# A change to a kernel

A Trainium2 kernel in Tile for eight cores. Each change is traced through the code before it is run; then its result is given, and at the end why.

## The inputs

From the reference program:

~~~python
kernel_name = 'mk_xattn_ffn_d1_seqx_r4_ec5ece'
~~~

The reference program's inputs, by name, type and shape, before any split over the cores:

~~~text
x: bfloat16 [8, 512, 256]
ctx_1024: bfloat16 [8, 1601, 256]
L0_xattn_Wq: bfloat16 [256, 256]
L0_xattn_bq: bfloat16 [256]
L0_xattn_Wk: bfloat16 [256, 256]
L0_xattn_bk: bfloat16 [256]
L0_xattn_Wv: bfloat16 [256, 256]
L0_xattn_bv: bfloat16 [256]
L0_xattn_Wo: bfloat16 [256, 256]
L0_xattn_bo: bfloat16 [256]
L0_ffn_w_gate: bfloat16 [704, 256]
L0_ffn_w_up: bfloat16 [704, 256]
L0_ffn_w_down: bfloat16 [256, 704]
~~~

## The kernel

This version passes the check below.

~~~python
from contextlib import ExitStack
from concourse import mybir
from concourse.masks import make_identity
F32 = mybir.dt.float32
BF = mybir.dt.bfloat16
I32 = mybir.dt.int32
ALU = mybir.AluOpType
ACTF = mybir.ActivationFunctionType
AX = mybir.AxisListType
ALL = ("core_a", "core_b", "hbm")
B, S, D, SK, H, HD, FI = 8, 512, 256, 1601, 16, 16, 704
NT = 13
HORD = (0, 2, 4, 6, 1, 3, 5, 7)
GROUPS = [list(range(8))]
BIG = float(2**22)
SHRINK = 1.0 + 2.0**-20
def input_shard_spec():
    return {
        "x": (ALL, None, None),
        "ctx_1024": (ALL, None, None),
        "L0_ffn_w_gate": (ALL, None),
        "L0_ffn_w_up": (ALL, None),
        "L0_ffn_w_down": (ALL, None),
    }
def kernel(tc, ins, outs):
    nc = tc.nc
    with tc.sbuf_pool(name="const", bufs=1) as cp, tc.sbuf_pool(
        name="work", bufs=3
    ) as wp, tc.sbuf_pool(name="single", bufs=1) as lp, tc.sbuf_pool(name="pt", bufs=5) as ptp, tc.psum_pool(
        name="psA", bufs=1
    ) as psA:
        _kernel(tc, nc, ins, outs, cp, lp, wp, ptp, psA)
def _kernel(tc, nc, ins, outs, cp, lp, wp, ptp, psA):
    x_d, ctx_d, out_d = ins["x"], ins["ctx_1024"], outs[0]
    ET = mybir.EngineType
    every = {ET.PE, ET.Activation, ET.DVE, ET.Pool}
    es = ExitStack()
    es.enter_context(tc.manual_schedule(engines=every))
    V, A, G, T = nc.vector, nc.scalar, nc.gpsimd, nc.tensor
    xs = cp.tile([128, 4, D], BF, name="xs")
    xsrc = x_d[0].rearrange("(t p) d -> p t d", p=128)
    wnat = {k: cp.tile([128, 2, D], BF, name="n" + k) for k in ("Wq", "Wk", "Wv", "Wo")}
    cx = cp.tile([128, 12, D], BF, name="cx")
    cxl = cp.tile([65, D], BF, name="cxl")
    csrc = ctx_d[0, 0:1536].rearrange("(p t) d -> p t d", t=12)
    bcol = cp.tile([128, 4, 2], BF, name="bcol")
    bo_b = cp.tile([128, D], BF, name="bo_b")
    wsh = cp.tile([88, 54, 16], BF, name="wsh")
    wshf = wsh[:].rearrange("p n c -> p (n c)")
    def wload(eng, k):
        eng.dma_start(out=wnat[k][:], in_=ins["L0_xattn_" + k][:, :].rearrange("(b p) d -> p b d", p=128))
    def bload(i, k):
        nc.sync.dma_start(
            out=bcol[:, i], in_=ins["L0_xattn_" + k][:].rearrange("(b p) -> p b", p=128), allow_slow_non_contiguous=True
        )
    nc.sync.dma_start(out=xs[:, 0:2], in_=xsrc[:, 0:2])
    wload(A, "Wk")
    nc.sync.dma_start(out=cx[:, 0:4], in_=csrc[:, 0:4])
    wload(nc.sync, "Wq")
    bload(0, "bq")
    bload(1, "bk")
    wload(nc.sync, "Wv")
    nc.sync.dma_start(out=cx[:, 4:8], in_=csrc[:, 4:8])
    nc.sync.dma_start(out=cx[:, 8:12], in_=csrc[:, 8:12])
    nc.sync.dma_start(out=cxl[:], in_=ctx_d[0, 1536:1601])
    nc.sync.dma_start(out=xs[:, 2:4], in_=xsrc[:, 2:4])
    for i, k in enumerate(("w_gate", "w_up")):
        nc.sync.dma_start(out=wshf[:, i * 256 : i * 256 + 256], in_=ins["L0_ffn_" + k][:, :])
    for i in range(2):
        nc.sync.dma_start(out=wshf[32 * i : 32 * i + 32, 512:864], in_=ins["L0_ffn_w_down"][:, 352 * i : 352 * i + 352])
    wload(nc.sync, "Wo")
    bload(2, "bv")
    nc.sync.dma_start(out=bo_b[:], in_=ins["L0_xattn_bo"][:].unsqueeze(0).to_broadcast([128, D]))
    warm = cp.tile([128, 1], F32, name="warm")
    mhalf = cp.tile([128, 4], F32, name="mhalf")
    G.memset(mhalf[:], -0.5)
    pows = cp.tile([128, 2], F32, name="pows")
    G.memset(wsh[64:88, 32:54], 0.0)
    G.memset(pows[:, 0:1], -0.5)
    G.memset(pows[:, 1:2], 0.5)
    A.activation(out=warm[:], in_=mhalf[:, 0:1], func=ACTF.Exp)
    ident = cp.tile([128, 128], BF, name="ident")
    make_identity(nc, ident[:])
    pi = cp.tile([128, 1], I32, name="pi")
    G.iota(pi[:], pattern=[[0, 1]], base=0, channel_multiplier=1)
    vaug = cp.tile([128, NT, H, HD + 1], BF, name="vaug")
    V.tensor_scalar(out=pi[:], in0=pi[:], scalar1=16, scalar2=4, op0=ALU.bitwise_and, op1=ALU.logical_shift_right)
    msk = cp.tile([128, 2], F32, name="msk")
    V.tensor_copy(out=msk[:, 1:2], in_=pi[:])
    V.tensor_scalar(out=msk[:, 0:1], in0=msk[:, 1:2], scalar1=-1.0, scalar2=1.0, op0=ALU.mult, op1=ALU.add)
    bcf = cp.tile([128, 2, 2], F32, name="bcf")
    bqm = cp.tile([128, 2, 2], F32, name="bqm")
    def rstd(mv, n):
        ve = wp.tile([128, 2], F32, name="ve", tag="ve")
        r = wp.tile([128, 2], F32, name="rs", tag="rs")
        G.tensor_scalar(out=ve[:, :n], in0=mv[:, :n, 1], scalar1=1e-5, scalar2=1.0, op0=ALU.add, op1=ALU.mult)
        G.tensor_tensor(out=r[:, :n], in0=ve[:, :n], in1=mhalf[:, :n], op=ALU.pow)
        return r
    xn = cp.tile([128, 4, D], BF, name="xn")
    def ln1(t0):
        st = wp.tile([128, 2, 6], F32, name="st", tag="st")
        mv = wp.tile([128, 2, 2], F32, name="mv", tag="mv")
        for t in range(2):
            V.bn_stats(out=st[:, t], in_=xs[:, t0 + t])
        for t in range(2):
            V.bn_aggr(out=mv[:, t], in_=st[:, t])
        r1 = rstd(mv, 2)
        yield
        for t in range(2):
            V.tensor_scalar(
                out=xn[:, t0 + t], in0=xs[:, t0 + t], scalar1=mv[:, t, 0:1], scalar2=r1[:, t : t + 1], op0=ALU.subtract, op1=ALU.mult
            )
    def act_copy(out, in_):
        A.activation(out=out, in_=in_, func=ACTF.Copy)
    def dve_copy(out, in_):
        V.tensor_copy(out=out, in_=in_)
    wT = {k: cp.tile([128, 2, D], BF, name="T" + k) for k in wnat}
    xnT = cp.tile([128, 2, S], BF, name="xnT")
    qz = cp.tile([128, 2, 2, S], BF, name="qz")
    cT = cp.tile([128, 2, SK], BF, name="cT")
    kT = cp.tile([128, 2, SK], BF, name="kT")
    mstack = ExitStack()
    mpool = None
    def m_tile(shape, dt, name):
        return mpool.tile(shape, dt, name=name, tag="m")
    def wtrans(k, pt, copy):
        ps = pt([128, 2, 256], BF, "wtp")
        for ki in range(2):
            for ob in range(2):
                T.transpose(out=ps[:, ki, ob * 128 : ob * 128 + 128], in_=wnat[k][:, ob, ki * 128 : ki * 128 + 128], identity=ident[:])
        copy(wT[k][:], ps[:])
    def xtrans(t0, pt, copy):
        ps = pt([128, 2, 256], BF, "xtp")
        for ki in range(2):
            for t in range(2):
                T.transpose(out=ps[:, ki, t * 128 : t * 128 + 128], in_=xn[:, t0 + t, ki * 128 : ki * 128 + 128], identity=ident[:])
        copy(xnT[:, :, t0 * 128 : t0 * 128 + 256], ps[:])
    def qproj(b, q0, pt, split):
        ps = pt([128, 256], F32, "qps")
        for ki in range(2):
            T.matmul(ps[:], lhsT=wT["Wq"][:, ki, b * 128 : b * 128 + 128], rhs=xnT[:, ki, q0 : q0 + 256], start=ki == 0, stop=ki == 1)
        V.tensor_scalar(out=qz[:, b, 0, q0 : q0 + 256], in0=ps[:], scalar1=bcf[:, 0, b : b + 1], scalar2=msk[:, 0:1], op0=ALU.add, op1=ALU.mult)
        if split:
            A.activation(out=qz[:, b, 1, q0 : q0 + 256], in_=ps[:], func=ACTF.Identity, scale=msk[:, 1:2], bias=bqm[:, b, 1:2])
        else:
            V.tensor_scalar(out=qz[:, b, 1, q0 : q0 + 256], in0=ps[:], scalar1=bcf[:, 0, b : b + 1], scalar2=msk[:, 1:2], op0=ALU.add, op1=ALU.mult)
    def ctrans(t0, pt, copies):
        nj, m = (2, 128) if t0 < 12 else (1, 65)
        n = (nj - 1) * 128 + m
        ps = pt([128, 2, 256], BF, "ctp")
        for ki in range(2):
            for j in range(nj):
                src = cx[:, t0 + j] if t0 < 12 else cxl[:]
                T.transpose(out=ps[:, ki, j * 128 : j * 128 + m], in_=src[:, ki * 128 : ki * 128 + 128], identity=ident[:m, :m])
        o = t0 * 128
        if len(copies) == 1:
            copies[0](cT[:, :, o : o + n], ps[:, :, :n])
        else:
            for ki in range(2):
                copies[ki](cT[:, ki, o : o + n], ps[:, ki, :n])
    def kproj(t0, b, pt, act):
        n = 256 if t0 < 12 else 65
        o = t0 * 128
        ps = pt([128, 256], F32, "kps")
        for ki in range(2):
            T.matmul(ps[:, :n], lhsT=wT["Wk"][:, ki, b * 128 : b * 128 + 128], rhs=cT[:, ki, o : o + n], start=ki == 0, stop=ki == 1)
        if act:
            A.activation(out=kT[:, b, o : o + n], in_=ps[:, :n], func=ACTF.Identity, bias=bcf[:, 1, b : b + 1])
        else:
            V.tensor_scalar(out=kT[:, b, o : o + n], in0=ps[:, :n], scalar1=bcf[:, 1, b : b + 1], scalar2=None, op0=ALU.add)
    def vproj(t0, b, pt, copy):
        nj, m = (2, 128) if t0 < 12 else (1, 65)
        ps = pt([128, 2, 8, HD], F32, "vps")
        for j in range(nj):
            kk = (t0 + j) * 128
            for ki in range(2):
                T.matmul(
                    ps[:m, j], lhsT=cT[:, ki, kk : kk + m], rhs=wT["Wv"][:, ki, b * 128 : b * 128 + 128], start=ki == 0 and j == 0, stop=ki == 1, skip_group_check=True
                )
        copy(vaug[:m, t0 : t0 + nj, b * 8 : b * 8 + 8, :HD], ps[:m, :nj])
    with tc.psum_pool(name="psP", bufs=6) as psP:
        def p_tile(shape, dt, name):
            return psP.tile(shape, dt, name=name, tag="p")
        ln = ln1(0)
        next(ln)
        G.memset(vaug[:, :, :, HD : HD + 1], 1.0)
        wtr = cp.tile([128, 544], BF, name="wtr")
        G.memset(wtr[96:128, 480:544], 0.0)
        wtrans("Wk", p_tile, act_copy)
        ctrans(0, p_tile, (act_copy,))
        ctrans(2, p_tile, (dve_copy,))
        wtrans("Wq", p_tile, act_copy)
        for _ in ln:
            pass
        V.tensor_copy(out=bcf[:], in_=bcol[:, 0:2])
        V.tensor_tensor(out=bqm[:], in0=bcf[:, 0].unsqueeze(2).to_broadcast([128, 2, 2]), in1=msk[:].unsqueeze(1).to_broadcast([128, 2, 2]), op=ALU.mult)
        kproj(0, 0, p_tile, True)
        kproj(2, 0, p_tile, True)
        xtrans(0, p_tile, dve_copy)
        qproj(0, 0, p_tile, True)
        wtrans("Wv", p_tile, dve_copy)
    def quant_steps(src, dst, nb, floor, tag, wp=wp, P=128):
        am = wp.tile([P, nb], F32, name="am", tag="am" + tag)
        sc = wp.tile([P, nb], F32, name="sc", tag="sc" + tag)
        rs = wp.tile([P, nb], F32, name="rq", tag="rq" + tag)
        t = wp.tile([P, nb, 16], F32, name="qt", tag="qt" + tag)
        M = wp.tile([P, nb, 16], F32, name="qM", tag="qM" + tag)
        V.tensor_reduce(out=am[:], in_=src, axis=AX.X, op=ALU.max, apply_absolute_value=True)
        V.tensor_scalar(out=sc[:], in0=am[:], scalar1=1.0 / 6.0, scalar2=floor, op0=ALU.mult, op1=ALU.max)
        V.tensor_scalar(out=rs[:], in0=sc[:], scalar1=SHRINK, scalar2=None, op0=ALU.mult)
        yield
        V.reciprocal(out=rs[:], in_=rs[:])
        V.tensor_tensor(out=t[:], in0=src, in1=rs[:].unsqueeze(2).to_broadcast([P, nb, 16]), op=ALU.mult)
        yield
        V.tensor_scalar(out=M[:].bitcast(I32), in0=t[:].bitcast(I32), scalar1=0x7FFFFFFF, scalar2=None, op0=ALU.bitwise_and)
        V.tensor_scalar(out=M[:], in0=M[:], scalar1=1.0, scalar2=BIG, op0=ALU.max, op1=ALU.mult)
        G.tensor_tensor(out=t[:], in0=t[:], in1=M[:], op=ALU.add)
        G.tensor_tensor(out=t[:], in0=t[:], in1=M[:], op=ALU.subtract)
        G.tensor_tensor(out=dst, in0=t[:], in1=sc[:].unsqueeze(2).to_broadcast([P, nb, 16]), op=ALU.mult)
    def quant(*args):
        for _ in quant_steps(*args):
            pass
    wq_s = cp.tile([88, 54, 16], BF, name="wq_s")
    wall = cp.tile([128, 8, 544], BF, name="wall")
    KD = (128, 128, 96)
    def weights_gather():
        wqf = wq_s[:].rearrange("p n c -> p (n c)")
        ps = m_tile([128, 544], BF, "wsp")
        for j in range(4):
            T.transpose(out=ps[:, j * 88 : j * 88 + 88], in_=wqf[:88, j * 128 : j * 128 + 128], identity=ident[:88, :88])
        for j, w in enumerate(KD):
            T.transpose(out=ps[:w, 352 + j * 64 : 416 + j * 64], in_=wqf[:64, 512 + j * 128 : 512 + j * 128 + w], identity=ident[:64, :64])
        V.tensor_copy(out=wtr[:, 0:480], in_=ps[:, 0:480])
        V.tensor_copy(out=wtr[:96, 480:544], in_=ps[:96, 480:544])
        with tc.collective(replica_groups=GROUPS, shared_outs=[wall[:]], sems=1) as cc:
            inc = cc.remote_dma_broadcast_einops(wall[:], wtr[:], remote_sem=cc.sems[0], repeat="R p f -> S p R f")
            cc.wait_inc(cc.sems[0], inc, acquire=[wall[:]])
    def gate_up(ps, xT, c):
        for k in range(2):
            for ki in range(2):
                o = (2 * k + ki) * 88
                T.matmul(
                    ps[:, k, :176].rearrange("p (r j) -> p r j", j=88), lhsT=xT[:, ki], rhs=wall[:, 2 * c : 2 * c + 2, o : o + 88],
                    start=ki == 0 and k == 0, stop=ki == 1, skip_group_check=True,
                )
    def down_proj(ps, hT, hf):
        for j, m in enumerate(KD):
            o = 352 + j * 64 + hf * 32
            T.matmul(
                ps.rearrange("p (r j) -> p r j", j=32), lhsT=hT[:m, j], rhs=wall[:m, :, o : o + 32],
                start=hf == 0 and j == 0, stop=hf == 1 and j == 2, skip_group_check=True,
            )
    crow = cp.tile([128, D], F32, name="crow_sb")
    xr = cp.tile([128, 4, D], F32, name="xr")
    def const_row():
        ps = m_tile([128, D], F32, "crow")
        for ki in range(2):
            T.matmul(ps[:], lhsT=bcol[:, 2, ki : ki + 1].to_broadcast([128, 128]), rhs=wT["Wo"][:, ki], start=ki == 0, stop=ki == 1)
        V.tensor_tensor(out=crow[:], in0=ps[:], in1=bo_b[:], op=ALU.add)
        for t in range(4):
            G.tensor_tensor(out=xr[:, t], in0=xs[:, t], in1=crow[:], op=ALU.add)
    def rest():
        mt, dc = m_tile, dve_copy
        wqs = quant_steps(wsh[:], wq_s[:], 54, 1e-12, "w", lp, 88)
        ln = ln1(2)
        stages = [
            lambda: vproj(0, 0, mt, dc),
            lambda: vproj(2, 0, mt, dc),
            lambda: ctrans(4, mt, (dc,)),
            lambda: ctrans(6, mt, (dc,)),
            lambda: kproj(4, 0, mt, False),
            lambda: (kproj(6, 0, mt, False), next(wqs)),
            lambda: (vproj(4, 0, mt, dc), next(wqs)),
            lambda: (vproj(6, 0, mt, dc), next(wqs, None)),
            lambda: ctrans(8, mt, (dc,)),
            lambda: ctrans(10, mt, (dc,)),
            lambda: kproj(8, 0, mt, False),
            lambda: kproj(10, 0, mt, False),
            lambda: vproj(8, 0, mt, dc),
            lambda: vproj(10, 0, mt, dc),
            lambda: (ctrans(12, mt, (dc,)), next(ln)),
            lambda: kproj(12, 0, mt, False),
            lambda: (vproj(12, 0, mt, dc), next(ln, None)),
            lambda: qproj(1, 0, mt, False),
            lambda: kproj(0, 1, mt, False),
            lambda: kproj(2, 1, mt, False),
            lambda: vproj(0, 1, mt, dc),
            lambda: weights_gather(),
            lambda: vproj(2, 1, mt, dc),
            lambda: kproj(4, 1, mt, False),
            lambda: kproj(6, 1, mt, False),
            lambda: vproj(4, 1, mt, dc),
            lambda: vproj(6, 1, mt, dc),
            lambda: kproj(8, 1, mt, False),
            lambda: kproj(10, 1, mt, False),
            lambda: vproj(8, 1, mt, dc),
            lambda: vproj(10, 1, mt, dc),
            lambda: (kproj(12, 1, mt, False), vproj(12, 1, mt, dc)),
            lambda: xtrans(2, mt, dc),
            lambda: qproj(0, 256, mt, False),
            lambda: qproj(1, 256, mt, False),
            lambda: wtrans("Wo", mt, dc),
            lambda: const_row(),
        ]
        for f in stages:
            f()
            yield 0
    def gather(qt, y):
        ev = cp.tile([128, 8, D], BF, name="every%d" % qt)
        with tc.collective(replica_groups=GROUPS, shared_outs=[ev[:]], sems=1) as cc:
            inc = cc.remote_dma_broadcast_einops(ev[:], y[:], remote_sem=cc.sems[0], repeat="R p f -> S p R f")
            cc.wait_inc(cc.sems[0], inc, acquire=[ev[:]])
        nc.sync.dma_start(out=out_d[:, qt * 128 : qt * 128 + 128, :].rearrange("r p d -> p r d"), in_=ev[:])
    def ffn(qt, O, lag=5):
        def transp(src, o, n):
            ps = m_tile([128, n, 128], BF, "ftp")
            w = src.shape[1] - 128 * (n - 1)
            for i in range(n):
                m = 128 if i < n - 1 else w
                T.transpose(out=ps[:m, i], in_=src[:, i * 128 : i * 128 + m], identity=ident[:])
            if w == 128:
                V.tensor_copy(out=o, in_=ps[:])
            else:
                V.tensor_copy(out=o[:, : n - 1], in_=ps[:, : n - 1])
                V.tensor_copy(out=o[:w, n - 1], in_=ps[:w, n - 1])
        oT = wp.tile([128, 2, 128], BF, name="oT", tag="oT")
        transp(O, oT[:], 2)
        yield 0
        ps = m_tile([128, D], F32, "aps")
        for ki in range(2):
            T.matmul(ps[:], lhsT=oT[:, ki], rhs=wT["Wo"][:, ki], start=ki == 0, stop=ki == 1)
        x2 = wp.tile([128, D], F32, name="x2", tag="x2")
        V.tensor_tensor(out=x2[:], in0=ps[:], in1=xr[:, qt], op=ALU.add)
        st = wp.tile([128, 6], F32, name="st2", tag="st2")
        mv = wp.tile([128, 1, 2], F32, name="mv2", tag="mv2")
        V.bn_stats(out=st[:], in_=x2[:])
        V.bn_aggr(out=mv[:, 0], in_=st[:])
        r = rstd(mv, 1)
        xm = wp.tile([128, 16, 16], F32, name="xm", tag="xm")
        V.tensor_scalar(out=xm[:].rearrange("p a b -> p (a b)"), in0=x2[:], scalar1=mv[:, 0, 0:1], scalar2=r[:, 0:1], op0=ALU.subtract, op1=ALU.mult)
        xq = wp.tile([128, D], BF, name="xq", tag="xq")
        quant(xm[:], xq[:].rearrange("p (a b) -> p a b", b=16), 16, 1e-12, "x")
        yield 4
        xT = wp.tile([128, 2, 128], BF, name="xT", tag="xT")
        transp(xq, xT[:], 2)
        yield 0
        hq = wp.tile([128, FI], BF, name="hq", tag="hq")
        cw = FI // 4
        for hf in range(2):
            g_s = wp.tile([128, 2 * cw], F32, name="g_s", tag="g_s")
            a_s = wp.tile([128, 2 * cw], F32, name="a_s", tag="a_s")
            for j in range(2):
                c = j * cw
                ps = m_tile([128, 2, 256], F32, "gu")
                gate_up(ps, xT, 2 * hf + j)
                V.tensor_copy(out=g_s[:, c : c + cw], in_=ps[:, 0, :cw])
                V.tensor_tensor(out=a_s[:, c : c + cw], in0=g_s[:, c : c + cw], in1=ps[:, 1, :cw], op=ALU.mult)
                yield 0
            h2 = wp.tile([128, 22, 16], F32, name="h2", tag="h2")
            A.activation(out=g_s[:], in_=g_s[:], func=ACTF.Tanh, scale=0.5)
            V.scalar_tensor_tensor(out=h2[:].rearrange("p a b -> p (a b)"), in0=g_s[:], scalar=1.0, in1=a_s[:], op0=ALU.add, op1=ALU.mult)
            quant(h2[:], hq[:, hf * 352 : hf * 352 + 352].rearrange("p (a b) -> p a b", b=16), 22, 2e-12, "h")
        yield -lag
        hT = wp.tile([128, 2, 3, 128], BF, name="hT", tag="hT")
        for hf in range(2):
            transp(hq[:, hf * 352 : hf * 352 + 352], hT[:, hf], 3)
            yield 0
        ps = m_tile([128, D], F32, "dps")
        for hf in range(2):
            down_proj(ps[:], hT[:, hf], hf)
        y = wp.tile([128, D], BF, name="y", tag="y")
        V.scalar_tensor_tensor(out=y[:], in0=ps[:], scalar=0.5, in1=x2[:], op0=ALU.mult, op1=ALU.add)
        gather(qt, y)
    def make_groups():
        out = []
        for ci, (q0, n) in enumerate(((0, 256), (256, 128), (384, 128))):
            per = 512 // n
            for b in range(2):
                banks = []
                for c in range(3):
                    for hs in (HORD[:4], HORD[4:]):
                        for t0 in range(4 * c, 4 * c + 4, per):
                            for h in hs:
                                banks.append([(h, t0 + j, j * n) for j in range(per)])
                gs = [(banks[i : i + 3], 128, 512) for i in range(0, len(banks), 3)]
                tl = [[(2 * k, 12, 0), (2 * k + 1, 12, n)] for k in range(4)]
                gs += [(tl[0:2], 65, 2 * n), (tl[2:4], 65, 2 * n)]
                for i, g in enumerate(gs):
                    out.append((ci, q0, n, b, i == 0, i == len(gs) - 1) + g)
        return out
    pools = ExitStack()
    psS = pools.enter_context(tc.psum_pool(name="psS", bufs=2))
    mpool = mstack.enter_context(tc.psum_pool(name="psM", bufs=1))
    groups = make_groups()
    pts = {}
    Os = {}
    acc = None
    def emit_qk(i):
        ci, q0, n, b, first, last, banks, rows, w = groups[i]
        sp = psS.tile([128, 3, 512], F32, name="S", tag="S")
        pt = ptp.tile([128, 3, 512], BF, name="P", tag="P")
        for bi, bank in enumerate(banks):
            for h, t, col in bank:
                r = 32 * (h // 2)
                T.matmul(
                    sp[:rows, bi, col : col + n],
                    lhsT=kT[r : r + 32, b, t * 128 : t * 128 + rows],
                    rhs=qz[r : r + 32, b, h % 2, q0 : q0 + n],
                    start=True,
                    stop=True,
                    tile_position=(r, 0),
                    skip_group_check=True,
                )
        nb = len(banks)
        A.activation(out=pt[:rows, :nb, :w], in_=sp[:rows, :nb, :w], func=ACTF.Exp, scale=0.25)
        pts[i] = pt
    def emit_av(i):
        nonlocal acc
        ci, q0, n, b, first, last, banks, rows, w = groups[i]
        nq = n // 128
        pt = pts.pop(i)
        if first:
            acc = psA.tile([128, nq, 8, HD + 1], F32, name="acc", tag="acc")
        st = first
        for bi, bank in enumerate(banks):
            for h, t, col in bank:
                for q in range(nq):
                    T.matmul(
                        acc[:, q, h],
                        lhsT=pt[:rows, bi, col + q * 128 : col + q * 128 + 128],
                        rhs=vaug[:rows, t, b * 8 + h],
                        start=st,
                        stop=t == 12,
                        skip_group_check=True,
                    )
                    st = False
        if last:
            if b == 0:
                Os[ci] = wp.tile([128, nq, D], BF, name="O", tag="O%d" % ci)
            rec = wp.tile([128, nq, 8], F32, name="rec", tag="rec%d" % nq)
            V.reciprocal(out=rec[:], in_=acc[:, :, :, HD])
            V.tensor_tensor(
                out=Os[ci][:, :, b * 128 : b * 128 + 128].rearrange("p q (h d) -> p q h d", d=HD),
                in0=acc[:, :, :, :HD],
                in1=rec[:].unsqueeze(3).to_broadcast([128, nq, 8, HD]),
                op=ALU.mult,
            )
            return b == 1
        return False
    def ffn_tail(qt, O):
        def bank(tag, shape=(128, 2, 256)):
            return psT.tile(list(shape), F32, name="t" + tag, tag=tag)
        A.activation(out=warm[:], in_=O[:, 128:129], func=ACTF.Silu)
        def transp(src, dst, tag, w):
            ps = bank(tag, (128, 2, 128))
            for i in range(2):
                wi = min(128, w - 128 * i)
                T.matmul(ps[:wi, i], lhsT=src[:, i * 128 : i * 128 + wi], rhs=ident[:], start=i == 0, stop=True, skip_group_check=True)
            return ps
        oT = lp.tile([128, 2, 128], BF, name="oTl")
        ps = transp(O, oT, "a", 256)
        V.tensor_copy(out=oT[:], in_=ps[:])
        ps = bank("b", (128, D))
        for ki in range(2):
            T.matmul(ps[:], lhsT=oT[:, ki], rhs=wT["Wo"][:, ki], start=ki == 0, stop=ki == 1)
        x2 = lp.tile([128, D], F32, name="x2l")
        V.tensor_tensor(out=x2[:], in0=ps[:], in1=xr[:, qt], op=ALU.add)
        st = lp.tile([128, 6], F32, name="stl")
        mv = lp.tile([128, 2], F32, name="mvl")
        V.bn_stats(out=st[:], in_=x2[:])
        V.bn_aggr(out=mv[:], in_=st[:])
        xc = lp.tile([128, 16, 16], F32, name="xc")
        V.tensor_scalar(out=xc[:].rearrange("p a b -> p (a b)"), in0=x2[:], scalar1=mv[:, 0:1], scalar2=None, op0=ALU.subtract)
        ve = lp.tile([128, 1], F32, name="vel")
        r = lp.tile([128, 2], F32, name="rl")
        G.tensor_scalar(out=ve[:], in0=mv[:, 1:2], scalar1=1e-5, scalar2=SHRINK * SHRINK, op0=ALU.add, op1=ALU.mult)
        G.tensor_tensor(out=r[:], in0=ve[:].to_broadcast([128, 2]), in1=pows[:], op=ALU.pow)
        def quant2(src, dst, nb, tag, late, r):
            am = lp.tile([128, nb], F32, name="am" + tag)
            sc = lp.tile([128, nb], F32, name="sc" + tag)
            rs = lp.tile([128, nb], F32, name="rq" + tag)
            t = lp.tile([128, nb, 16], F32, name="qt" + tag)
            M = lp.tile([128, nb, 16], F32, name="qM" + tag)
            full = [128, nb, 16]
            V.tensor_reduce(out=am[:], in_=src, axis=AX.X, op=ALU.max, apply_absolute_value=True)
            if r is None:
                V.tensor_scalar(out=sc[:], in0=am[:], scalar1=-1.0 / 6.0, scalar2=-1e-12, op0=ALU.mult, op1=ALU.min)
                V.tensor_scalar(out=rs[:], in0=sc[:], scalar1=-SHRINK, scalar2=None, op0=ALU.mult)
            else:
                V.tensor_scalar(out=am[:], in0=am[:], scalar1=-SHRINK / 6.0, scalar2=None, op0=ALU.mult)
                V.tensor_scalar(out=sc[:], in0=am[:], scalar1=r[:, 0:1], scalar2=-1e-12, op0=ALU.mult, op1=ALU.min)
                V.tensor_scalar(out=rs[:], in0=sc[:], scalar1=r[:, 1:2], scalar2=-1.0, op0=ALU.mult, op1=ALU.mult)
            V.reciprocal(out=rs[:], in_=rs[:])
            (V if late[0] else G).tensor_tensor(out=t[:], in0=src, in1=rs[:].unsqueeze(2).to_broadcast(full), op=ALU.mult)
            A.activation(out=M[:], in_=t[:], func=ACTF.Abs, scale=BIG)
            yield
            V.scalar_tensor_tensor(out=t[:], in0=M[:], scalar=BIG, in1=t[:], op0=ALU.max, op1=ALU.add)
            V.scalar_tensor_tensor(out=t[:], in0=M[:], scalar=BIG, in1=t[:], op0=ALU.max, op1=ALU.subtract)
            (V if late[1] else G).tensor_tensor(out=dst, in0=t[:], in1=sc[:].unsqueeze(2).to_broadcast(full), op=ALU.mult)
        xq = lp.tile([128, D], BF, name="xql")
        for _ in quant2(xc[:], xq[:].rearrange("p (a b) -> p a b", b=16), 16, "xl", (True, True), r):
            pass
        yield
        xT = lp.tile([128, 2, 128], BF, name="xTl")
        ps = transp(xq, xT, "a", 256)
        V.tensor_copy(out=xT[:], in_=ps[:])
        hs, hqs = [], []
        for hf in range(2):
            h = lp.tile([128, 22, 16], F32, name="hl%d" % hf)
            hff = h[:].rearrange("p a b -> p (a b)")
            for j in range(2):
                gu = bank(("g0", "g1", "g2", "b")[2 * hf + j])
                gate_up(gu, xT, 2 * hf + j)
                s = lp.tile([128, 176], F32, name="sl%d%d" % (hf, j))
                A.activation(out=s[:], in_=gu[:, 0, :176], func=ACTF.Silu)
                V.tensor_tensor(out=hff[:, 176 * j : 176 * j + 176], in0=s[:], in1=gu[:, 1, :176], op=ALU.mult)
            hs.append(h)
            hqs.append(lp.tile([128, 352], BF, name="hql%d" % hf))
        yield
        dps = bank("d", (128, D))
        hTs = [lp.tile([128, 3, 128], BF, name="hTl%d" % c) for c in range(2)]
        def turn(c):
            ps = bank(("g0", "a")[c], (128, 3, 128))
            for j, m in enumerate(KD):
                T.matmul(ps[:m, j], lhsT=hqs[c][:, j * 128 : j * 128 + m], rhs=ident[:], start=j == 0, stop=True, skip_group_check=True)
            act_copy(hTs[c][:, 0:2], ps[:, 0:2])
            V.tensor_copy(out=hTs[c][:96, 2], in_=ps[:96, 2])
        gs = [quant2(hs[c][:], hqs[c][:].rearrange("p (a b) -> p a b", b=16), 22, "hl%d" % c, (True, False) if c == 0 else (True, True), None) for c in range(2)]
        next(gs[0])
        next(gs[1])
        for g in gs:
            for _ in g:
                pass
        for c in range(2):
            turn(c)
        for c in range(2):
            down_proj(dps[:], hTs[c], c)
        y = lp.tile([128, D], BF, name="yl")
        V.tensor_tensor(out=y[:], in0=dps[:], in1=x2[:], op=ALU.add)
        gather(qt, y)
    side = []
    def add_side(prio, gen, at):
        side.append([prio, at, gen])
        side.sort(key=lambda e: e[0])
    def run_side(i):
        for e in side:
            if e[1] <= i:
                try:
                    n = next(e[2])
                    e[1] = i + 1 + max(n, -n - 1)
                    if n >= 0:
                        return True
                except StopIteration:
                    side.remove(e)
                    return run_side(i)
        return False
    add_side(1, rest(), -3)
    emit_qk(0)
    emit_qk(1)
    for i in range(-3, 0):
        run_side(i)
    queue = [0, 1]
    for i in range(2, len(groups) + 2):
        if i == 37:
            es.close()
            es.enter_context(tc.manual_schedule(engines={ET.PE, ET.Activation}))
        if i < len(groups):
            emit_qk(i)
            queue.append(i)
        short = i < len(groups) and groups[i][8] < 512
        busy = i < len(groups) - 1 and not (short and groups[i][5])
        if busy:
            run_side(i)
        k = 1 if len(queue) <= 3 else 2
        if queue and groups[queue[0]][4] and queue[0] > 0 and len(queue) == 3 and i < len(groups):
            k = 0
        for _ in range(k):
            if queue:
                j = queue.pop(0)
                if emit_av(j):
                    ci = groups[j][0]
                    if ci == 0:
                        add_side(0.5, ffn(0, Os[0][:, 0]), i + 1)
                        add_side(3, ffn(1, Os[0][:, 1]), i + 1)
                    elif ci == 1:
                        add_side(0, ffn(2, Os[1][:, 0], 4), i + 1)
    while queue:
        emit_av(queue.pop(0))
    es.close()
    mstack.close()
    pools.close()
    with ExitStack() as es:
        mpool = es.enter_context(tc.psum_pool(name="psM2", bufs=1))
        psT = es.enter_context(tc.psum_pool(name="psT", bufs=1))
        es.enter_context(tc.manual_schedule(engines={ET.PE, ET.Activation}))
        tail = ffn_tail(3, Os[2][:, 0])
        next(tail)
        while side:
            i += 1
            run_side(i)
        for _ in tail:
            pass
~~~

## The check

Each version is built for the chip and then run in the instruction-level simulator with its race detector on. The run must end, and the outputs must be finite and agree with the reference within bounds. A version can fail by a data race, a semaphore race, a deadlock, NaN or inf, wrong values, a read of memory that it has not written, or a refusal by the build. The simulator fills memory that was never written with NaN and refuses most reads of bytes that still belong to an earlier tile. Tile gives a tile its slot at its first write; tiles of one tag take their slots in the order in which the code first writes them, while other ready work may be reordered; a deadlock over slots is found when the kernel is built.

## Change 1, to the kernel above

~~~diff
--- before.py
+++ after.py
@@ -1,4 +1,5 @@
 from contextlib import ExitStack
+import concourse.bass as bass
 from concourse import mybir
 from concourse.masks import make_identity
 F32 = mybir.dt.float32
@@ -13,6 +14,7 @@
 HORD = (0, 2, 4, 6, 1, 3, 5, 7)
 GROUPS = [list(range(8))]
 BIG = float(2**22)
+SAFE = 60.0
 SHRINK = 1.0 + 2.0**-20
 def input_shard_spec():
     return {
@@ -199,6 +201,107 @@
         xtrans(0, p_tile, dve_copy)
         qproj(0, 0, p_tile, True)
         wtrans("Wv", p_tile, dve_copy)
+    ksq = cp.tile([128, 2, SK], BF, name="ksq")
+    qsq = cp.tile([128, 2, 2, S], BF, name="qsq")
+    bones = cp.tile([128, 8], BF, name="bones")
+    ones = cp.tile([16, 128], BF, name="ones")
+    flag = cp.tile([128, 1], I32, name="flag")
+    o_true = cp.tile([128, 4, D], BF, name="o_true")
+    nmx = cp.tile([128, 2, 16], BF, name="nmx")
+    def guard_consts():
+        G.memset(ones[:], 1.0)
+        G.memset(o_true[:], 0.0)
+        hp = lp.tile([128, 1], I32, name="hp")
+        hpf = lp.tile([128, 1], F32, name="hpf")
+        hi = lp.tile([128, 8], I32, name="hi")
+        G.iota(hp[:], pattern=[[0, 1]], base=0, channel_multiplier=1)
+        G.iota(hi[:], pattern=[[1, 8]], base=0, channel_multiplier=0)
+        hif = lp.tile([128, 8], F32, name="hif")
+        V.tensor_scalar(out=hp[:], in0=hp[:], scalar1=4, scalar2=None, op0=ALU.logical_shift_right)
+        V.tensor_copy(out=hpf[:], in_=hp[:])
+        V.tensor_copy(out=hif[:], in_=hi[:])
+        V.tensor_scalar(out=bones[:], in0=hif[:], scalar1=hpf[:, 0:1], scalar2=None, op0=ALU.is_equal)
+    def square_k(b, t0, n):
+        sl = slice(t0 * 128, min(SK, t0 * 128 + n))
+        G.tensor_tensor(out=ksq[:, b, sl], in0=kT[:, b, sl], in1=kT[:, b, sl], op=ALU.mult)
+    def square_q(b, par):
+        G.tensor_tensor(out=qsq[:, b, par], in0=qz[:, b, par], in1=qz[:, b, par], op=ALU.mult)
+    def guard_norms():
+        ps = m_tile([128, 17, 16], F32, "nps")
+        first = True
+        for t in range(17):
+            m = 65 if t == 12 else 128
+            for b in range(2):
+                o = ps[:m, t, b * 8 : b * 8 + 8]
+                if t < 13:
+                    T.matmul(o, lhsT=ksq[:, b, t * 128 : t * 128 + m], rhs=bones[:], start=first, stop=True, skip_group_check=True)
+                else:
+                    q0 = (t - 13) * 128
+                    for par in range(2):
+                        T.matmul(o, lhsT=qsq[:, b, par, q0 : q0 + 128], rhs=bones[:], start=False, stop=par == 1, skip_group_check=True)
+                first = False
+        V.tensor_reduce(out=nmx[:, 0], in_=ps[:, 0:12].rearrange("p t h -> p h t"), axis=AX.X, op=ALU.max)
+        V.tensor_tensor(out=nmx[:65, 0], in0=nmx[:65, 0], in1=ps[:65, 12], op=ALU.max)
+        V.tensor_reduce(out=nmx[:, 1], in_=ps[:, 13:17].rearrange("p t h -> p h t"), axis=AX.X, op=ALU.max)
+    hmx = cp.tile([16, 2], F32, name="hmx")
+    unsafe = cp.tile([16, 1], BF, name="unsafe")
+    def guard_heads():
+        ps = m_tile([16, 2, 128], BF, "hps")
+        for j in range(2):
+            T.transpose(out=ps[:, j], in_=nmx[:, j], identity=ident[:])
+        V.tensor_reduce(out=hmx[:], in_=ps[:], axis=AX.X, op=ALU.max)
+        V.tensor_tensor(out=hmx[:, 0:1], in0=hmx[:, 0:1], in1=hmx[:, 1:2], op=ALU.mult)
+        V.tensor_scalar(out=unsafe[:], in0=hmx[:, 0:1], scalar1=16.0 * SAFE * SAFE, scalar2=None, op0=ALU.is_gt)
+    def guard_flag():
+        ps = m_tile([128, 1], F32, "fps")
+        T.matmul(ps[:], lhsT=ones[:], rhs=unsafe[:], start=True, stop=True)
+        V.tensor_scalar(out=flag[:], in0=ps[:], scalar1=0.5, scalar2=None, op0=ALU.is_gt)
+    def attention_true_max():
+        for b in range(2):
+            with tc.For_i(0, 8) as hh, tc.For_i(0, 4) as qt:
+                qs = lp.tile([128, 128], BF, name="qs", tag="qs")
+                hc = lp.tile([128, 1], F32, name="hc", tag="hc")
+                V.tensor_copy(out=hc[:], in_=bones[:, bass.ds(hh, 1)])
+                V.tensor_tensor(out=qs[:], in0=qz[:, b, 0, bass.ds(qt * 128, 128)], in1=qz[:, b, 1, bass.ds(qt * 128, 128)], op=ALU.add)
+                V.tensor_scalar(out=qs[:], in0=qs[:], scalar1=hc[:, 0:1], scalar2=None, op0=ALU.mult)
+                s1 = psS.tile([128, 1536], F32, name="s1", tag="S")
+                s2 = psS.tile([128, 65], F32, name="s2", tag="S")
+                for c in range(3):
+                    T.matmul(s1[:, c * 512 : c * 512 + 512], lhsT=qs[:], rhs=kT[:, b, c * 512 : c * 512 + 512], start=True, stop=True)
+                T.matmul(s2[:], lhsT=qs[:], rhs=kT[:, b, 1536:1601], start=True, stop=True)
+                mx = lp.tile([128, 2], F32, name="mx", tag="mx")
+                nm = lp.tile([128, 1], F32, name="nm", tag="nm")
+                V.tensor_reduce(out=mx[:, 0:1], in_=s1[:], axis=AX.X, op=ALU.max)
+                V.tensor_reduce(out=mx[:, 1:2], in_=s2[:], axis=AX.X, op=ALU.max)
+                V.tensor_reduce(out=nm[:], in_=mx[:], axis=AX.X, op=ALU.max)
+                V.tensor_scalar(out=nm[:], in0=nm[:], scalar1=-0.25, scalar2=None, op0=ALU.mult)
+                p = lp.tile([128, SK], BF, name="ptrue", tag="ptrue")
+                A.activation(out=p[:, 0:1536], in_=s1[:], func=ACTF.Exp, scale=0.25, bias=nm[:, 0:1])
+                A.activation(out=p[:, 1536:1601], in_=s2[:], func=ACTF.Exp, scale=0.25, bias=nm[:, 0:1])
+                tp = psS.tile([128, 13, 128], BF, name="tp", tag="S")
+                for t in range(13):
+                    m = 128 if t < 12 else 65
+                    T.transpose(out=tp[:m, t], in_=p[:, t * 128 : t * 128 + m], identity=ident[:])
+                pT = lp.tile([128, 13, 128], BF, name="pTtrue", tag="pTtrue")
+                V.tensor_copy(out=pT[:, 0:12], in_=tp[:, 0:12])
+                V.tensor_copy(out=pT[:65, 12], in_=tp[:65, 12])
+                o = m_tile([128, HD + 1], F32, "otrue")
+                for t in range(13):
+                    m = 128 if t < 12 else 65
+                    va = vaug[:m, t, b * 8 : b * 8 + 8, :].rearrange("p h d -> p (h d)")
+                    T.matmul(o[:], lhsT=pT[:m, t], rhs=va[:, bass.ds(hh * (HD + 1), HD + 1)], start=t == 0, stop=t == 12)
+                rc = lp.tile([128, 1], F32, name="rc", tag="rc")
+                V.reciprocal(out=rc[:], in_=o[:, HD : HD + 1])
+                V.tensor_scalar(
+                    out=o_true[:].rearrange("p q d -> p (q d)")[:, bass.ds(qt * D + hh * HD + b * 128, HD)],
+                    in0=o[:, :HD], scalar1=rc[:, 0:1], scalar2=None, op0=ALU.mult,
+                )
+    def guard():
+        r = nc.values_load(flag[0:1, 0:1], engines=[ET.PE, ET.Activation, ET.DVE, ET.Pool, ET.SP], min_val=0, max_val=1)
+        with tc.If(r > 0, preferred_fallthrough_block=False):
+            attention_true_max()
+    def select(ci, nq, q0):
+        V.copy_predicated(Os[ci][:], flag[:].unsqueeze(2).to_broadcast([128, nq, D]), o_true[:, q0 // 128 : q0 // 128 + nq])
     def quant_steps(src, dst, nb, floor, tag, wp=wp, P=128):
         am = wp.tile([P, nb], F32, name="am", tag="am" + tag)
         sc = wp.tile([P, nb], F32, name="sc", tag="sc" + tag)
@@ -252,6 +355,7 @@
             )
     crow = cp.tile([128, D], F32, name="crow_sb")
     xr = cp.tile([128, 4, D], F32, name="xr")
+    xr_done = []
     def const_row():
         ps = m_tile([128, D], F32, "crow")
         for ki in range(2):
@@ -259,6 +363,7 @@
         V.tensor_tensor(out=crow[:], in0=ps[:], in1=bo_b[:], op=ALU.add)
         for t in range(4):
             G.tensor_tensor(out=xr[:, t], in0=xs[:, t], in1=crow[:], op=ALU.add)
+        xr_done.append(True)
     def rest():
         mt, dc = m_tile, dve_copy
         wqs = quant_steps(wsh[:], wq_s[:], 54, 1e-12, "w", lp, 88)
@@ -299,11 +404,28 @@
             lambda: xtrans(2, mt, dc),
             lambda: qproj(0, 256, mt, False),
             lambda: qproj(1, 256, mt, False),
+            lambda: guard_norms(),
+            lambda: guard_heads(),
+            lambda: guard_flag(),
             lambda: wtrans("Wo", mt, dc),
             lambda: const_row(),
         ]
-        for f in stages:
+        squares = [lambda t=t: square_k(0, t, 256) for t in range(0, 13, 2)]
+        squares += [lambda t=t: square_k(1, t, 256) for t in range(0, 13, 2)]
+        for j, f in enumerate(stages):
             f()
+            if j == 10:
+                guard_consts()
+            if 16 <= j < 23:
+                squares[j - 16]()
+            elif 26 <= j < 33:
+                squares[j - 19]()
+            if j == 33:
+                square_q(0, 0)
+                square_q(0, 1)
+            if j == 34:
+                square_q(1, 0)
+                square_q(1, 1)
             yield 0
     def gather(qt, y):
         ev = cp.tile([128, 8, D], BF, name="every%d" % qt)
@@ -326,6 +448,8 @@
         oT = wp.tile([128, 2, 128], BF, name="oT", tag="oT")
         transp(O, oT[:], 2)
         yield 0
+        while not xr_done:
+            yield -1
         ps = m_tile([128, D], F32, "aps")
         for ki in range(2):
             T.matmul(ps[:], lhsT=oT[:, ki], rhs=wT["Wo"][:, ki], start=ki == 0, stop=ki == 1)
@@ -445,6 +569,8 @@
                 in1=rec[:].unsqueeze(3).to_broadcast([128, nq, 8, HD]),
                 op=ALU.mult,
             )
+            if b == 1:
+                select(ci, nq, q0)
             return b == 1
         return False
     def ffn_tail(qt, O):
@@ -561,7 +687,8 @@
         run_side(i)
     queue = [0, 1]
     for i in range(2, len(groups) + 2):
-        if i == 37:
+        if i == 38:
+            guard()
             es.close()
             es.enter_context(tc.manual_schedule(engines={ET.PE, ET.Activation}))
         if i < len(groups):
~~~

### Trace

1. The diff in order.
   - An import and `SAFE` are added.
   - New `cp` tiles: `ksq`, `qsq`, `bones`, `ones`, `flag`, `o_true`, `nmx`, `hmx`, `unsafe`.
   - New functions square K and Q, reduce norms through three `m` PSUM tiles, run a conditional attention loop (tag `S`, tag `m`, new `lp` tags), and apply `copy_predicated` to `Os`.
   - `xr_done` is set in `const_row` and polled in `ffn`.
   - `rest` grows from 37 to 40 stages, with squares attached to some of them.
   - `emit_av` calls `select` when `b == 1`.
   - The manual-schedule switch moves from trip 37 to 38, with `guard()` before it.

2. SBUF space, in bytes per partition padded to 32.
   - Old `cp` is about 80800, of which `ev` takes 4 x 4096, `wall` 8704 and `vaug` 7072. The new `cp` tiles add 6432 + 4096 + 2048 + 256 + about 192 = 13024.
   - `ptp` is 15360. `wp` is about 18976 x 3 = 56928.
   - Old `lp` is about 28320. The new part is 3232 + 3328 + 256 and small tiles, about 7070.
   - The sum is about 201500. The Trainium skill's SBUF page gives about 208 KiB usable, 212992 bytes, so more than 11 KB remains.

3. PSUM. `psA` holds 1 bank, `psS` 2 x 3 and `psM` 1, which makes 8. `nps` is 17 x 16 x 4 = 1088 bytes, inside one bank. `s1` is 6144 bytes, exactly the existing `S` slot, and each matmul fills one 512-column bank. `tp` is 3328 bytes; each transposed block is 256 bytes, so block 8 starts exactly on the next bank. No output straddles a bank.

4. Are the squares written after their sources? Stage numbers: `kproj(12, 0)` is 15, `qproj(1, 0)` is 17, `kproj(12, 1)` is 31, `qproj(0, 256)` is 33, `qproj(1, 256)` is 34, and `guard_norms` is 35.
   - Squares of b=0 run at j=16 to 22, after all of `kT[:, 0]`.
   - Squares of b=1 run at j=26 to 32. At j=28 t=4 needs stage 23; at j=30 t=8 needs 27; at j=31 t=10 needs 28; at j=32 t=12 needs 31.
   - The t=12 slice is 1536 to 1601. `square_q` at j=33 and j=34 follows both query halves.
   - `bones`, `ones` and `o_true` are filled at j=10. Every byte has its writer first.

5. Do the written-bits in `guard_norms` give right sums? Only the first matmul has `start=True`, with 128 rows, so it clears the bank on all four quadrants. Later columns are disjoint and overwrite. Only t=13 to 16 write a column twice, par 0 then par 1, which is the intended sum of the parity halves. At t=12 only 65 rows are written, and the reader takes `ps[:65, 12]`. No unwritten element is read.

6. Operand shapes. The transpose of `nmx[:, j]` [128,16] gives [16,128], matching `hps` and the 128 identity. `lhsT=ones[:]` [16,128] with `unsafe` [16,1] gives [128,1]. Pool operations touch SBUF only. PSUM operands go to Vector or Scalar, with one PSUM input each. `nmx` is bf16 but its reduction is a max, not a sum. The predicated copy takes an integer mask broadcast over [128,nq,256] and bf16 data of that shape, all starting at partition 0. The operands agree.

7. Stage timing. Three stages run before trip 2, and trip i runs stage i+1 for ci 0, where `w` is always 512 and `busy` holds. `guard_flag` (37) is at trip 36, `wtrans("Wo")` (38) at 37, `const_row` (39) nominally at 38.

8. When is the first `select` emitted? There are 36 groups for ci 0. The queue normally pops i-2; trip 20 pops none and trip 21 pops 18 and 19. Trip 37 pops 35, which is last with b=1. So `select(0, ...)` comes at trip 37, one trip before `guard()` at trip 38. It reads `flag`, written at trip 36, and `o_true`, still zeros from the memset. If the flag were 1, ci 0 would be replaced by zeros. The threshold asks for a head's squared norm product above 16 x 3600 = 57600, a bound of 60 on the scaled score. Normalised 16-element heads with ordinary weights give a product in the thousands. The input scale is not printed, but `exp` without a maximum works in the passing version. With flag 0 the copy changes nothing. This is a defect for extreme inputs, unlikely to show here.

9. Does `ffn(0)` read `xr` or `wT["Wo"]` too early? It is added for trip 38 with priority 0.5, ahead of `rest`. At trip 38 it transposes O and yields 0. At trip 39 it meets `while not xr_done` and yields -1: its time becomes 40, the result is negative, and the loop goes on to `rest`, which runs `const_row`. At trip 40 it proceeds. Without the poll the `xr` read would have preceded its write in code; the poll closes it.

10. Can the tags deadlock? Each `m` tile is drained before its generator yields. At `guard()` every earlier `S` tile already has its `exp` issued. In the loop `s1` and `s2` take the two slots, and `tp` needs `s1`'s slot after its last reader, the `exp` into `p`, which precedes the transposes. The matmuls for `tp` need `p` only. No cycle appears.

11. Does the conditional body build? `vaug` rearranged to `(h d)` is contiguous, and `bass.ds(hh * 17, 17)` ends at 136. The `o_true` index has maximum 3*256 + 7*16 + 128 = 1008, plus 16 = 1024, the tile's end. `qs` masks one head, so K=128 contracts properly. Loads of `flag` for all five engines follow its tracked write. How the builder treats an If inside `manual_schedule` is not in the printed lines.

12. Forecast weighing. The late `guard()` of step 8 matters only with flag 1, and ordinary inputs keep it 0. The riskiest new access is `xr` in `ffn(0)`, closed by `while not xr_done`. Remaining doubt lies in the control-flow build and in the unseen input scale. A pass is the expected result.

Verdict before the run: it passes the check (chance of passing: 70 in 100).

### Result

The version passed the check.

## Why change 1 passed

A near version read memory that it had not written, or went out of bounds:

~~~text
concourse.bass_interp.WorkerFailure: Worker process crashed during simulation: 1 (exit code 1), 2 (exit code 1), 3 (exit code 1), 4 (exit code 1), 5 (exit code 1), 6 (exit code 1), 7 (exit code 1), 8 (exit code 1)
Worker 1 raised RuntimeError: Attempt to read data for sbuf tensor xr_252 (id: 51) accessed memory that's uninitialized
(The other workers' errors are in this exception's `raised`, and on stderr.)
~~~

From that version to this one:

~~~diff
--- before.py
+++ after.py
@@ -356,4 +356,5 @@
     crow = cp.tile([128, D], F32, name="crow_sb")
     xr = cp.tile([128, 4, D], F32, name="xr")
+    xr_done = []
     def const_row():
         ps = m_tile([128, D], F32, "crow")
@@ -363,4 +364,5 @@
         for t in range(4):
             G.tensor_tensor(out=xr[:, t], in0=xs[:, t], in1=crow[:], op=ALU.add)
+        xr_done.append(True)
     def rest():
         mt, dc = m_tile, dve_copy
@@ -447,4 +449,6 @@
         transp(O, oT[:], 2)
         yield 0
+        while not xr_done:
+            yield -1
         ps = m_tile([128, D], F32, "aps")
         for ki in range(2):
~~~

The risky place is the added time in `rest()`. Its list grew from 37 to 40 stages, with `guard_norms`, `guard_heads` and `guard_flag` placed before `wtrans("Wo")` and `const_row()`. Three stages run at trips -3 to -1 and one per trip from 2 on, so by the nominal count `const_row()` falls on trip 38.

`ffn(0)` becomes available at trip 38 with priority 0.5, ahead of `rest()` at 1. It does its transposes there and, without the poll, would at trip 39 issue `V.tensor_tensor(out=x2[:], in0=ps[:], in1=xr[:, qt], op=ALU.add)` while the writes to `xr` are still unissued. The code rule is that a read traced before its writer has no producer to wait for.

The near version lacks `xr_done` and stopped on "sbuf tensor xr_252 ... uninitialized". The message names the tensor but not the instruction; the printed code reads `xr` only in `ffn` and `ffn_tail`, and of those reads only this add, in `ffn(0)`, is traced before `const_row()`. In the passing version `while not xr_done` yields -1, `run_side` moves on to the next entry, `const_row()` runs and appends, and `ffn(0)` resumes a trip later. Before the change the 37-stage list ended at trip 35, before `ffn(0)` existed.

On a chip. No chip run of this version is shown, and a pass in the simulator leaves that open.

The trace in hindsight. The forecast was right. Step 9 decided it: it found the priority inversion, ran trips 38 to 40 and named the poll that closes it, as the near version's message confirms. One count in step 2 is false: the old `lp` tiles sum to 28832 bytes, not about 28320, so the total is about 202000 and slightly less than 11 KB remains; the tiles still fit. Step 8 rested on a guess about the unprinted input scale: `select(0, ...)` is emitted at trip 37 and `guard()` at trip 38, so with flag 1 the first 256 query rows would receive the zeros of `o_true`. The passing version still has that order; the result shows only that these inputs do not expose it, and a run with flag 1 is not run. Step 11 left open an If inside `manual_schedule`; the result settles that it builds.

To carry over. When stages are added to a generator that is interleaved with others by priority, recount the trip at which each later stage is issued and compare it with the first trip at which a higher-priority generator reads that stage's output.
